# A change to a kernel

A Trainium2 kernel in raw Bass. Each change is traced through the code before it is run; then its result is given, and at the end why.

## The inputs

From the reference program:

~~~python
kernel_name = 'mk_adaln_d1_jaxref_r8_610ca8'
~~~

The reference program's inputs, by name, type and shape:

~~~text
L0_attn_hidden_states: float32 [1, 1024, 512]
L0_attn_scales_q: float32 [4, 4096]
L0_attn_scales_k: float32 [4, 1024]
L0_attn_scales_v: float32 [4, 1024]
L0_attn_scales_o: float32 [32, 512]
L0_attn_qw_q: int32 [512, 4096]
L0_attn_qw_k: int32 [512, 1024]
L0_attn_qw_v: int32 [512, 1024]
L0_attn_qw_o: int32 [4096, 512]
L0_ffn_W_gate: float16 [1792, 512]
L0_ffn_W_up: float16 [1792, 512]
L0_ffn_W_down: float16 [512, 1792]
L0_c: float32 [1, 512]
L0_wmod: float32 [512, 3072]
~~~

## The kernel

This version passes the check below. Parts that the changes do not touch are left out, as marked.

~~~python
from contextlib import ExitStack
import concourse.bass as bass
from concourse import mybir
ALU = mybir.AluOpType
ACT = mybir.ActivationFunctionType
AX = mybir.AxisListType
F32 = mybir.dt.float32
F32R = mybir.dt.float32r
BF16 = mybir.dt.bfloat16
F16 = mybir.dt.float16
I32 = mybir.dt.int32
P = 128
S, H = 1024, 512
NH, NKV, HD = 32, 8, 128
HPG = NH // NKV
M = 1792
KT = H // P
ST = S // P
QB = 512
NB = S // QB
TPB = QB // P
UNITS = NB * HPG
TILES = UNITS * TPB
JOBS = 2 + 2 * HPG
JWK, JWV, JWQ, JWO = 0, 1, 2, 2 + HPG
SCALE = float(HD) ** -0.5
EPS = 1e-5
# ... lines 28 to 30 left out
def f32(ap):
    return ap.bitcast(F32)
class Allocator:
    def __init__(self, nc, ctx):
# ... lines 35 to 148 stand in the diff
        sbuf, psum, sem = al.sbuf, al.psum, al.sem
# ... lines 150 to 159 stand in the diff
        w_full = sbuf("w_full", [P, 2, H])
        qT_hi, qT_lo = sbuf("qT_hi", [P, 2, QB], F32R), sbuf("qT_lo", [P, 2, QB], F32R)
        swapped, roped = sbuf("swapped", [P, QB]), sbuf("roped", [P, QB])
        cosed, sined = sbuf("cosed", [P, QB]), sbuf("sined", [P, QB])
# ... lines 164 to 179 stand in the diff
        k_proj, k_swapped, k_cos, k_sin, k_roped, k_hi_done, k_lo_done = (
            sem(n) for n in ("k_proj", "k_swapped", "k_cos", "k_sin", "k_roped", "k_hi_done", "k_lo_done"))
        v_proj, v_copied, v_turned, v_hi_done, v_lo_done = (
            sem(n) for n in ("v_proj", "v_copied", "v_turned", "v_hi_done", "v_lo_done"))
        q_proj, q_swapped, q_cos, q_sin, q_roped, q_hi_done, q_lo_done = (
            sem(n) for n in ("q_proj", "q_swapped", "q_cos", "q_sin", "q_roped", "q_hi_done", "q_lo_done"))
        scores_ready, max_ready, probs_ready = sem("scores_ready"), sem("max_ready"), sem("probs_ready")
        turn_ready, turn_hi, turn_lo = sem("turn_ready"), sem("turn_hi"), sem("turn_lo")
        recip_ready, r_stored, r_loaded = sem("recip_ready"), sem("r_stored"), sem("r_loaded")
        ctx_ready, ctx_scaled, ctx_hi_done, ctx_lo_done = (
            sem(n) for n in ("ctx_ready", "ctx_scaled", "ctx_hi_done", "ctx_lo_done"))
        out_ready, out_added = sem("out_ready"), sem("out_added")
        block = ctx.enter_context(nc.Block())
# ... lines 193 to 201 left out
        AHEAD = JWO
# ... lines 203 to 246 left out
        KEYS, VALUES = [ps[:, 0, :], ps[:, 1, :]], [ps[:, 2, :], ps[:, 3, :]]
        VTURN = ps[:, 4:6, :].rearrange("p a n -> p (a n)")
        @block.sync
        def _(sp):
            def load_job(g, k, slot):
                sp.dma_start(w_int[:, slot, :], wjobs[g, k]).then_inc(w_loaded[slot], 16)
                sp.dma_start(w_scale[:, slot, :], sjobs[g, k].partition_broadcast(P)).then_inc(w_loaded[slot], 16)
            def spread_recip(g, u, loads):
                sp.wait_ge(recip_ready, g * UNITS + u + 1)
                sp.dma_start(r_scratch[u % 2].rearrange("(t p) -> p t", p=P), row_recip[:, u % 2, :],
                             allow_slow_non_contiguous=True).then_inc(r_stored, 16)
                for job in loads:
# ... lines 259 to 265 stand in the diff
                if k == 1:
                    sp.dma_start(cosT[:, :], cos_dram).then_inc(tables_loaded, 16)
                    sp.dma_start(sinT[:, :], sin_dram).then_inc(tables_loaded, 16)
            for g, k, number, slot in all_jobs(0, False)[:2]:
                sp.wait_ge(w_dequant, number - 1)
                load_job(g, k, slot)
            def body(g, first, last):
                jobs = [(x[0], x[1]) for x in all_jobs(g, last)[2:]]
                if not last:
                    jobs += [(g + 1, JWO), (g + 1, JWO + 1)]
                for u in range(UNITS):
# ... lines 277 to 289 stand in the diff
                pool.tensor_tensor(lo, w_full[:, slot, :], f32(hi), ALU.subtract).then_inc(w_lo_done, 1)
            def q_add(unit):
                pool.wait_ge(q_sin, unit + 1)
                pool.tensor_tensor(roped[:, :], cosed[:, :], sined[:, :], ALU.add).then_inc(q_roped, 1)
            def ctx_lo_part(g, u):
# ... lines 295 to 301 stand in the diff
                for u in range(UNITS):
                    if not (last and u == UNITS - 1):
# ... lines 304 to 317 left out
        def _(act):
            def w_hi(number, k, slot):
                act.wait_ge(w_dequant, number + 1)
                act.copy(w_parts(k)[0], w_full[:, slot, :]).then_inc(w_hi_done, 1)
# ... lines 322 to 339 left out
            def k_swap(g, half):
                act.wait_ge(k_proj, g * NB + half + 1)
                if half:
                    act.wait_ge(k_sin, g * NB + half)
                swap_halves(KEYS[half]).then_inc(k_swapped, 1)
            def k_hi(g, half):
                act.wait_ge(k_roped, g * NB + half + 1)
                act.copy(kT_hi[:, half * QB:(half + 1) * QB], roped_k[:, half, :]).then_inc(k_hi_done, 1)
            def v_copy(g, half):
                act.wait_ge(v_proj, g * NB + half + 1)
                act.copy(vT[:, half * QB:(half + 1) * QB], VALUES[half]).then_inc(v_copied, 1)
# ... lines 351 to 357 stand in the diff
            k_swap(0, 1)
            k_hi(0, 1)
            v_copy(0, 0)
            v_copy(0, 1)
            q_swap(0, CTX)
            v_hi_part(0)
            q_hi(0, 0)
            def body(g, first, last):
                for n in range(TILES):
# ... lines 367 to 375 left out
                    if 2 <= t < 2 + len(jobs):
                        _, k, number, slot = jobs[t - 2]
# ... lines 378 to 403 left out
        def _(dve):
            def dequant(g, k, number, slot, count):
                dve.wait_ge(w_loaded[slot], count * 32)
                if not (isinstance(number, int) and number < 2):
                    dve.wait_ge(w_lo_done, number - 1)
                dve.scalar_tensor_tensor(out=w_full[:, slot, :], in0=w_int[:, slot, :], scalar=-ZERO,
                                         in1=w_scale[:, slot, :], op0=ALU.add, op1=ALU.mult).then_inc(w_dequant, 1)
# ... lines 411 to 443 left out
            def turn(g, n):
                for c, j0, nj in chunks_of(n):
                    hi, lo = turned_parts(n, j0, nj)
                    dve.wait_ge(turn_hi, g * CHUNKS + c + 1)
                    dve.tensor_tensor(lo, chunk(c % 2, nj), f32(hi), ALU.subtract).then_inc(turn_lo, 1)
            def recip(g, u):
                dve.wait_ge(probs_ready, g * TILES + (u + 1) * TPB)
                dve.reciprocal(row_recip[:, u % 2, :], row_sum[:, u % 2, :]).then_inc(recip_ready, 1)
            def ctx_scale(g, u):
                dve.wait_ge(ctx_ready, g * UNITS + u + 1)
                dve.wait_ge(r_loaded, (g * UNITS + u + 1) * 16)
                dve.wait_ge(ctx_lo_done, g * UNITS + u + 1)
                dve.tensor_tensor(ctx_full[:, :], CTX, r_spread[:, u % 2, :], ALU.mult).then_inc(ctx_scaled, 1)
# ... lines 457 to 471 stand in the diff
                pending = None
                for n in range(TILES):
                    u, t = n // TPB, n % TPB
                    width = (u // HPG * TPB + t + 1) * P
                    more = not (last and u == UNITS - 1)
# ... lines 477 to 485 left out
                    if t == 0 and more:
                        q_rope(g * UNITS + u + 1, (u + 1) % UNITS, PROJ)
                    if t == 2 and more:
                        q_lo_part(g * UNITS + u + 1, u + 1)
                    jobs = jobs_in(g, u, last)
                    if 1 <= t < 1 + len(jobs):
                        gj, k, number, slot = jobs[t - 1]
                        before = sum(len(x) for x in JOBS_IN[:u]) + t - 1
# ... lines 494 to 499 stand in the diff
                if not last:
                    k_rope(g + 1, 0)
                turn(g, TILES - 2)
                if not last:
                    k_rope(g + 1, 1)
                    k_lo_part(g + 1, 0)
# ... lines 506 to 511 stand in the diff
                else:
                    for i in range(TPB):
                        out_add(NKV * ST - TPB + i, TPB + i, ps[:, i, :])
            over_groups(dve, body)
        @block.tensor
        def _(pe):
            def projected(out, w_hi, w_lo, b, tiles=range(KT)):
                c = slice(b * QB, (b + 1) * QB)
                for kt in tiles:
                    pe.matmul(out, w_hi[:, kt, :], hT_hi[:, kt, c], start=(kt == 0), stop=False)
                    pe.matmul(out, w_hi[:, kt, :], hT_lo[:, kt, c], start=False, stop=False)
                    mm = pe.matmul(out, w_lo[:, kt, :], hT_hi[:, kt, c], start=False, stop=(kt == KT - 1))
                return mm
# ... lines 525 to 553 left out
            def times_v(g, u, side):
# ... lines 555 to 563 left out
                for j in range(tiles):
# ... lines 565 to 567 left out
                    mm = pe.matmul(CTX[:, c], v_lo[:, j, :], pT_hi[:, at, c], start=False, stop=(j == tiles - 1))
                if side == 1:
                    mm.then_inc(ctx_ready, 1)
            def project_out(tt, out):
                q = slice(tt * P, (tt + 1) * P)
                for h in range(HPG):
                    pe.matmul(out, ctx_hi[:, h, q], wo_hi[h][:, :], start=(h == 0), stop=False)
                    pe.matmul(out, ctx_hi[:, h, q], wo_lo[h][:, :], start=False, stop=False)
                    mm = pe.matmul(out, ctx_lo[:, h, q], wo_hi[h][:, :], start=False, stop=(h == HPG - 1))
                mm.then_inc(out_ready, 1)
            def keys(g):
                for half in range(NB):
                    projected(KEYS[half], wk_hi, wk_lo, half).then_inc(k_proj, 1)
            def values(g, half):
                if half == 0 and not (isinstance(g, int) and g == 0):
                    pe.wait_ge(probs_ready, g * TILES)
                projected(VALUES[half], wv_hi, wv_lo, half).then_inc(v_proj, 1)
            def turn_values(g):
                pe.wait_ge(v_copied, (g + 1) * NB)
# ... lines 587 to 595 stand in the diff
            pe.wait_ge(w_lo_done, 3)
            projected(CTX, wq_hi[0], wq_lo[0], 0).then_inc(q_proj, 1)
            pe.wait_ge(w_lo_done, 4)
# ... lines 599 to 604 stand in the diff
                    u, t = n // TPB, n % TPB
                    if n + 1 < TILES:
                        scores(g, n + 1)
                    elif not last:
                        pe.wait_ge(probs_ready, g * TILES + n)
                        keys(g + 1)
# ... lines 611 to 623 left out
                    if quarters:
                        w = (u + 2) % UNITS
                        if quarters[0] == 0:
# ... lines 627 to 630 left out
                            if u + 2 >= UNITS:
                                k = JWQ + w % HPG
                                number = [x[2] for x in all_jobs(g, last) if x[1] == k][0]
                                pe.wait_ge(w_lo_done, number + 1)
                        mm = projected(PROJ, wq_hi[w % HPG], wq_lo[w % HPG], w // HPG, quarters)
                        if quarters[-1] == KT - 1:
                            mm.then_inc(q_proj, 1)
                    if n:
                        turn(g, n - 1)
# ... lines 640 to 645 stand in the diff
                times_v(g, UNITS - 1, 1)
                if not last:
# ... lines 648 to 650 left out
                else:
                    pe.wait_ge(ctx_lo_done, 1 + NKV * UNITS)
# ... lines 653 to 723 stand in the diff
        mid_hi = [sbuf(f"ffn_mid_hi{s}", [P, QB], F32R) for s in range(2)]
# ... lines 725 to 731 stand in the diff
        block = ctx.enter_context(nc.Block())
        PAIRS = MT // 2
        def over_steps(eng, body, first=0, after=None):
            for b in range(NB):
# ... lines 736 to 738 left out
                with eng.Fori(first, PAIRS - 1) as i:
# ... lines 740 to 743 left out
                if after is not None:
# ... lines 745 to 752 stand in the diff
                        return
                    i_next = 0
                else:
                    i_next = i + 1
# ... lines 757 to 767 stand in the diff
                m = b * MT + i * 2 + s
                act.wait_ge(gate_up, m + 1)
                act.activation(gated[:, s, :], ps[:, 2 * s, :], ACT.Silu).then_inc(silued, 1)
                act.wait_ge(product, m + 1)
                act.copy(mid_hi[s][:, :], mid[:, s, :]).then_inc(hi_done, 1)
            over_steps(act, body)
        @block.vector
        def _(dve):
            def cast_gu(count, s):
                dve.wait_ge(loaded[s], count * 16)
                dve.tensor_copy(w_gu[s][:, :, :].rearrange("p a n -> p (a n)"), raw[:, s, 0:2 * H]).then_inc(gu_cast, 1)
            def cast_down(s):
                dve.tensor_copy(w_down[s][:, :], raw[:, s, 2 * H:3 * H]).then_inc(down_cast, 1)
            def body(b, i, s):
                m = b * MT + i * 2 + s
                end = isinstance(i, int) and i == PAIRS - 1 and b == NB - 1
                dve.wait_ge(silued, m + 1)
                dve.tensor_tensor(mid[:, s, :], gated[:, s, :], ps[:, 2 * s + 1, :], ALU.mult).then_inc(product, 1)
                if not end:
                    cast_gu(b * PAIRS + i + 2, s)
                if not (end and s == 1):
                    if not (isinstance(m, int) and m == 0):
                        dve.wait_ge(down, m)
                    cast_down(1 - s)
                dve.wait_ge(hi_done, m + 1)
                dve.tensor_tensor(mid_lo[s][:, :], mid[:, s, :], f32(mid_hi[s][:, :]), ALU.subtract).then_inc(lo_done, 1)
            def after(b):
                dve.wait_ge(down, (b + 1) * MT)
                for t in range(TPB):
                    i = b * TPB + t
                    dve.tensor_tensor(fin[:, t, :], ps[:, 4 + t, :], gate, ALU.mult).then_inc(scaled, 1)
                    dve.wait_ge(scaled, i + 1)
                    dve.tensor_tensor(x[:, i, :], x[:, i, :], fin[:, t, :], ALU.add).then_inc(added, 1)
            cast_gu(1, 0)
            cast_gu(1, 1)
            cast_down(0)
            over_steps(dve, body, first=1, after=after)
        @block.tensor
        def _(pe):
# ... lines 807 to 819 left out
            def project_down(m, s, first=False, last=False):
                pe.wait_ge(lo_done, m + 1)
                for t in range(TPB):
                    q = slice(t * P, (t + 1) * P)
                    pe.matmul(ps[:, 4 + t, :], mid_hi[s][:, q], w_down[s][:, :], start=first, stop=False)
                    mm = pe.matmul(ps[:, 4 + t, :], mid_lo[s][:, q], w_down[s][:, :], start=False, stop=last)
# ... lines 826 to 838 left out
def build(nc, x, wmod, c, wjobs, sjobs, ffn, cos, sin, ident_dram, masks_dram, r_scratch, out):
    ctx = ExitStack()
    with ctx:
        al = Allocator(nc, ctx)
        hT_hi, hT_lo = al.sbuf("hT_hi", [P, KT, S], F32R), al.sbuf("hT_lo", [P, KT, S], F32R)
# ... lines 844 to 863 stand in the diff
    import numpy as np
    import concourse.bacc as bacc
    from concourse.bass_utils import run_bass_kernel_spmd
    def by_head(w, heads):
        return w.reshape(-1, P, heads, HD).transpose(2, 1, 0, 3).reshape(heads, P, -1)
# ... lines 869 to 875 left out
    wjobs = jobs(by_head(array(L0_attn_qw_k), NKV), by_head(array(L0_attn_qw_v), NKV),
                 by_head(array(L0_attn_qw_q), NH), array(L0_attn_qw_o).reshape(NH, HD, H))
    sjobs = jobs(scale_by_head(array(L0_attn_scales_k), NKV), scale_by_head(array(L0_attn_scales_v), NKV),
# ... lines 879 to 881 left out
    ffn = np.ascontiguousarray(np.concatenate(
# ... lines 883 to 886 left out
    cos = np.ascontiguousarray(np.concatenate([np.cos(angle), np.cos(angle)], axis=1).T.astype(np.float32))
    sin = np.ascontiguousarray(np.concatenate([-np.sin(angle), np.sin(angle)], axis=1).T.astype(np.float32))
    bf16 = mybir.dt.np(BF16)
    masks = np.zeros((P, 2, P), bf16)
# ... lines 891 to 897 left out
    r_scratch = nc.dram_tensor("r_scratch", (2, QB), F32, kind="Internal").ap()
# ... lines 899 to 903 left out
~~~

## The check

Each version is built for the chip and then run in the instruction-level simulator with its race detector on. The run must end, and the outputs must be finite and agree with the reference within bounds. A version can fail by a data race, a semaphore race, a deadlock, NaN or inf, wrong values, a read of memory that it has not written, or a refusal by the build. The simulator fills memory that was never written with NaN and refuses most reads of bytes that still belong to an earlier tile. The race detector takes semaphore waits and drains, with what follows from them, as order. Queue order serves between TensorE's matmuls and transposes, except in the row-tile case below; on another engine it does not order a compute instruction's write after an earlier compute instruction's read, whatever the distance. It also counts as data races, when nothing orders them, two engines on one PSUM bank and 32-partition quadrant, reads included; two matmuls from different row tiles of one tiling mode into one bank and quadrant; and two Pool instructions in which different Q7 cores both read or both write the same 16 partitions, the cores being counted from each operand's start partition. A wait on an engine's compute instruction covers its earlier compute instructions. Most reads of SBUF or PSUM bytes last written under another tensor's name are refused, padding included.

## Change 1, to the kernel above

~~~diff
--- before.py
+++ after.py
@@ -35,114 +35,88 @@
         self.nc, self.ctx = nc, ctx
     def sbuf(self, name, shape, dt=F32):
         return self.ctx.enter_context(self.nc.sbuf_tensor(name, shape, dt))
+    def sbuf_shared(self, name, shape, shared_shape=None):
+        with self.nc.sbuf_tensor(name + "_place", shared_shape or shape, F32) as place:
+            pass
+        return self.sbuf(name, shape, F32R), place
     def psum(self, name, shape, dt=F32):
         return self.ctx.enter_context(self.nc.psum_tensor(name, shape, dt))
     def sem(self, name):
         return self.ctx.enter_context(self.nc.semaphore(name))
-def normalise_phase(nc, tag, x_dram, x_sb, wmod_dram, c_dram, ident, hT_hi, hT_lo):
-    ctx = ExitStack()
-    with ctx:
-        al = Allocator(nc, ctx)
-        sbuf, psum, sem = al.sbuf, al.psum, (lambda n: al.sem(tag + n))
-        wmod = sbuf(tag + "wmod", [P, KT, 2 * H])
-        c_col, c_silu = sbuf(tag + "c_col", [P, KT]), sbuf(tag + "c_silu", [P, KT])
-        mod, scale1 = sbuf(tag + "mod", [P, 2 * KT]), sbuf(tag + "scale1", [P, KT])
-        x = x_sb if x_sb is not None else sbuf(tag + "x", [P, ST, H])
-        stats, mv = sbuf(tag + "stats", [P, ST, 6]), sbuf(tag + "mv", [P, ST, 2])
-        std, rstd = sbuf(tag + "std", [P, ST]), sbuf(tag + "rstd", [P, ST])
-        xn = sbuf(tag + "xn", [P, ST, H])
-        z = sbuf(tag + "z", [P, 2, QB])
-        ps_mod, ps_t = psum(tag + "ps_mod", [P, 512]), psum(tag + "ps_t", [P, 2, 512])
-        mod_loaded, silu_done, mod_ready, mod_copied = (sem(n) for n in ("mod_loaded", "silu_done", "mod_ready",
-                                                                         "mod_copied"))
-        x_loaded = [sem(f"x_loaded{b}") for b in range(NB)]
-        stats_done, aggr_done, var_done, std_done, rstd_done, xn_done = (
-            sem(n) for n in ("stats_done", "aggr_done", "var_done", "std_done", "rstd_done", "xn_done"))
-        turned, modulated, hi_done, lo_done = (sem(n) for n in ("turned", "modulated", "hi_done", "lo_done"))
-        block = ctx.enter_context(nc.Block())
-        @block.sync
-        def _(sp):
-            if x_sb is None:
-                for b in range(NB):
-                    sp.dma_start(x[:, b * TPB:(b + 1) * TPB, :],
-                                 x_dram[b * QB:(b + 1) * QB, :].rearrange("(t p) n -> p t n", p=P))\
-                        .then_inc(x_loaded[b], 16)
-        @block.gpsimd
-        def _(pool):
-            pool.dma_start(c_col[:, :], c_dram).then_inc(mod_loaded, 16)
-            pool.dma_start(wmod[:, :, :], wmod_dram.rearrange("(t p) n -> p t n", p=P)).then_inc(mod_loaded, 16)
-        @block.vector
-        def _(dve):
-            for b in range(NB):
-                tiles = range(b * TPB, (b + 1) * TPB)
-                if x_sb is None:
-                    dve.wait_ge(x_loaded[b], 16)
-                for i in tiles:
-                    dve.bn_stats(stats[:, i, :], x[:, i, :]).then_inc(stats_done, 1)
-                for i in tiles:
-                    dve.wait_ge(stats_done, i + 1)
-                    dve.bn_aggr(mv[:, i, :], stats[:, i, :]).then_inc(aggr_done, 1)
-                half = slice(b * TPB, (b + 1) * TPB)
-                dve.wait_ge(aggr_done, (b + 1) * TPB)
-                dve.tensor_scalar(std[:, half], mv[:, half, 1], EPS, None, ALU.add).then_inc(var_done, 1)
-                dve.wait_ge(std_done, b + 1)
-                dve.reciprocal(rstd[:, half], std[:, half]).then_inc(rstd_done, 1)
-                dve.wait_ge(rstd_done, b + 1)
-                for i in tiles:
-                    dve.tensor_scalar(xn[:, i, :], x[:, i, :], mv[:, i, 0:1], rstd[:, i:i + 1],
-                                      ALU.subtract, ALU.mult).then_inc(xn_done, 1)
-            dve.wait_ge(mod_ready, 1)
-            dve.tensor_copy(mod[:, :], ps_mod[:, 0:2 * KT]).then_inc(mod_copied, 1)
-            dve.tensor_scalar(scale1[:, :], ps_mod[:, KT:2 * KT], 1.0, None, ALU.add).then_inc(mod_copied, 1)
-            for n in range(NB * KT):
-                b, kt = n // KT, n % KT
-                c = slice(b * QB, (b + 1) * QB)
-                dve.wait_ge(hi_done, n + 1)
-                dve.tensor_tensor(hT_lo[:, kt, c], z[:, n % 2, :], f32(hT_hi[:, kt, c]),
-                                  ALU.subtract).then_inc(lo_done, 1)
-        @block.scalar
-        def _(act):
-            for b in range(NB):
-                half = slice(b * TPB, (b + 1) * TPB)
-                act.wait_ge(var_done, b + 1)
-                act.activation(std[:, half], std[:, half], ACT.Sqrt).then_inc(std_done, 1)
-            act.wait_ge(mod_loaded, 32)
-            act.activation(c_silu[:, :], c_col[:, :], ACT.Silu).then_inc(silu_done, 1)
-            act.wait_ge(mod_copied, 2)
-            for n in range(NB * KT):
-                b, kt = n // KT, n % KT
-                act.wait_ge(turned, n + 1)
-                if n >= 2:
-                    act.wait_ge(lo_done, n - 1)
-                act.activation(z[:, n % 2, :], ps_t[:, n % 2, :], ACT.Identity, bias=mod[:, kt:kt + 1],
-                               scale=scale1[:, kt:kt + 1]).then_inc(modulated, 1)
-                act.wait_ge(modulated, n + 1)
-                act.copy(hT_hi[:, kt, b * QB:(b + 1) * QB], z[:, n % 2, :]).then_inc(hi_done, 1)
-        @block.tensor
-        def _(pe):
-            pe.wait_ge(silu_done, 1)
-            for j in range(2 * KT):
-                for kt in range(KT):
-                    mm = pe.matmul(ps_mod[:, j:j + 1], wmod[:, kt, j * P:(j + 1) * P], c_silu[:, kt:kt + 1],
-                                   start=(kt == 0), stop=(kt == KT - 1))
-            mm.then_inc(mod_ready, 1)
-            for n in range(NB * KT):
-                b, kt = n // KT, n % KT
-                if kt == 0:
-                    pe.wait_ge(xn_done, (b + 1) * TPB)
-                if n >= 2:
-                    pe.wait_ge(modulated, n - 1)
-                for t in range(TPB):
-                    mm = pe.transpose(ps_t[:, n % 2, t * P:(t + 1) * P], xn[:, b * TPB + t, kt * P:(kt + 1) * P],
-                                      ident[:, :])
-                mm.then_inc(turned, 1)
+class Normalise:
+    def __init__(self, nc, al, tag, x, xn, z, banks, shift, scale1, ident, hT_hi, hT_lo):
+        self.nc, self.x, self.xn, self.z, self.banks, self.shift, self.scale1 = nc, x, xn, z, banks, shift, scale1
+        self.ident, self.hT_hi, self.hT_lo = ident, hT_hi, hT_lo
+        self.stats, self.mv = al.sbuf(tag + "stats", [P, ST, 6]), al.sbuf(tag + "mv", [P, ST, 2])
+        self.var, self.std = al.sbuf(tag + "var", [P, ST]), al.sbuf(tag + "std", [P, ST])
+        self.rstd, self.fix = al.sbuf(tag + "rstd", [P, ST]), al.sbuf(tag + "fix", [P, ST])
+        (self.stats_done, self.aggr_done, self.var_done, self.std_done, self.rstd_done, self.xn_done, self.turned,
+         self.modulated, self.hi_done, self.lo_done) = (
+            al.sem(tag + n) for n in ("stats_done", "aggr_done", "var_done", "std_done", "rstd_done", "xn_done",
+                                      "turned", "modulated", "hi_done", "lo_done"))
+    def tokens_dve(self, dve, b):
+        x, mv, var, std, rstd, fix = self.x, self.mv, self.var, self.std, self.rstd, self.fix
+        tiles, half = range(b * TPB, (b + 1) * TPB), slice(b * TPB, (b + 1) * TPB)
+        for i in tiles:
+            dve.bn_stats(self.stats[:, i, :], x[:, i, :]).then_inc(self.stats_done, 1)
+        for i in tiles:
+            dve.wait_ge(self.stats_done, i + 1)
+            dve.bn_aggr(mv[:, i, :], self.stats[:, i, :]).then_inc(self.aggr_done, 1)
+        dve.wait_ge(self.aggr_done, (b + 1) * TPB)
+        dve.tensor_scalar(var[:, half], mv[:, half, 1], EPS, None, ALU.add).then_inc(self.var_done, 1)
+        step = 5 * b
+        dve.wait_ge(self.std_done, b + 1)
+        dve.reciprocal(rstd[:, half], std[:, half]).then_inc(self.rstd_done, 1)
+        dve.wait_ge(self.rstd_done, step + 1)
+        dve.tensor_tensor(fix[:, half], rstd[:, half], rstd[:, half], ALU.mult).then_inc(self.rstd_done, 1)
+        dve.wait_ge(self.rstd_done, step + 2)
+        dve.tensor_tensor(fix[:, half], fix[:, half], var[:, half], ALU.mult).then_inc(self.rstd_done, 1)
+        dve.wait_ge(self.rstd_done, step + 3)
+        dve.tensor_scalar(fix[:, half], fix[:, half], -0.5, 1.5, ALU.mult, ALU.add).then_inc(self.rstd_done, 1)
+        dve.wait_ge(self.rstd_done, step + 4)
+        dve.tensor_tensor(rstd[:, half], rstd[:, half], fix[:, half], ALU.mult).then_inc(self.rstd_done, 1)
+        dve.wait_ge(self.rstd_done, step + 5)
+        for i in tiles:
+            dve.tensor_scalar(self.xn[:, i, :], x[:, i, :], mv[:, i, 0:1], rstd[:, i:i + 1],
+                              ALU.subtract, ALU.mult).then_inc(self.xn_done, 1)
+    def root_act(self, act, b):
+        half = slice(b * TPB, (b + 1) * TPB)
+        act.wait_ge(self.var_done, b + 1)
+        act.activation(self.std[:, half], self.var[:, half], ACT.Sqrt).then_inc(self.std_done, 1)
+    def piece_pe(self, pe, n):
+        b, kt = n // KT, n % KT
+        if kt == 0:
+            pe.wait_ge(self.xn_done, (b + 1) * TPB)
+        if n >= 2:
+            pe.wait_ge(self.modulated, n - 1)
+        for t in range(TPB):
+            mm = pe.transpose(self.banks[n % 2][:, t * P:(t + 1) * P],
+                              self.xn[:, b * TPB + t, kt * P:(kt + 1) * P], self.ident[:, :])
+        mm.then_inc(self.turned, 1)
+    def piece_act(self, act, n):
+        b, kt = n // KT, n % KT
+        act.wait_ge(self.turned, n + 1)
+        if n >= 2:
+            act.wait_ge(self.lo_done, n - 1)
+        act.activation(self.z[:, n % 2, :], self.banks[n % 2], ACT.Identity, bias=self.shift[:, kt:kt + 1],
+                       scale=self.scale1[:, kt:kt + 1]).then_inc(self.modulated, 1)
+        act.wait_ge(self.modulated, n + 1)
+        act.copy(self.hT_hi[:, kt, b * QB:(b + 1) * QB], self.z[:, n % 2, :]).then_inc(self.hi_done, 1)
+    def piece_lo(self, eng, n):
+        b, kt = n // KT, n % KT
+        c = slice(b * QB, (b + 1) * QB)
+        eng.wait_ge(self.hi_done, n + 1)
+        eng.tensor_tensor(self.hT_lo[:, kt, c], self.z[:, n % 2, :], f32(self.hT_hi[:, kt, c]),
+                          ALU.subtract).then_inc(self.lo_done, 1)
 def chunks_of(n):
     b, t = n // (HPG * TPB), n % TPB
     first = n if b == 0 else HPG * TPB + 2 * (n - HPG * TPB)
     width = b * TPB + t + 1
     return [(first + k, TPB * k, min(TPB, width - TPB * k)) for k in range(b + 1)]
 CHUNKS = HPG * TPB * 3
-def attention_phase(nc, hT_hi, hT_lo, acc, ident, identb, maskb, wjobs, sjobs, cos_dram, sin_dram, r_scratch):
+def attention_phase(nc, hT_hi, hT_lo, acc, ident, masks, pT_hi, pT_lo, x, mod_cols, x_again, x_dram, wmod_dram, c_dram,
+                    wjobs, sjobs, cos_dram, sin_dram, ident_dram, masks_dram, r_scratch):
+    identb, maskb = masks[:, 0, :], masks[:, 1, :]
     ctx = ExitStack()
     with ctx:
         al = Allocator(nc, ctx)
@@ -150,10 +124,11 @@
         cosT, sinT = sbuf("cosT", [P, S]), sbuf("sinT", [P, S])
         kT_hi, kT_lo = sbuf("kT_hi", [P, S], F32R), sbuf("kT_lo", [P, S], F32R)
         v_hi, v_lo = sbuf("v_hi", [P, ST, HD], F32R), sbuf("v_lo", [P, ST, HD], F32R)
-        wk_hi, wk_lo = sbuf("wk_hi", [P, KT, HD], F32R), sbuf("wk_lo", [P, KT, HD], F32R)
-        wv_hi, wv_lo = sbuf("wv_hi", [P, KT, HD], F32R), sbuf("wv_lo", [P, KT, HD], F32R)
-        wq_hi = [sbuf(f"wq_hi{h}", [P, KT, HD], F32R) for h in range(HPG)]
-        wq_lo = [sbuf(f"wq_lo{h}", [P, KT, HD], F32R) for h in range(HPG)]
+        kv_parts = [al.sbuf_shared(n, [P, KT, HD], [P, H]) for n in ("wk_hi", "wk_lo", "wv_hi", "wv_lo")]
+        q_parts = [[al.sbuf_shared(f"wq_{n}{h}", [P, KT, HD], [P, H]) for n in ("hi", "lo")] for h in range(HPG)]
+        (wk_hi, wk_lo, wv_hi, wv_lo), kv_places = [x[0] for x in kv_parts], [x[1] for x in kv_parts]
+        wq_hi, wq_lo = [x[0][0] for x in q_parts], [x[1][0] for x in q_parts]
+        q_places = [[part[1] for x in q_parts[h:h + 2] for part in x] for h in (0, 2)]
         wo_hi = [sbuf(f"wo_hi{h}", [P, H], F32R) for h in range(HPG)]
         wo_lo = [sbuf(f"wo_lo{h}", [P, H], F32R) for h in range(HPG)]
         w_int, w_scale = sbuf("w_int", [P, 2, H], I32), sbuf("w_scale", [P, 2, H])
@@ -164,16 +139,33 @@
         probs = sbuf("probs", [P, 2, S])
         vT = probs[:, 0, :]
         roped_k = sbuf("roped_k", [P, NB, QB])
-        pT_hi, pT_lo = sbuf("pT_hi", [P, ST, QB], F32R), sbuf("pT_lo", [P, ST, QB], F32R)
-        ctx_hi, ctx_lo = sbuf("ctx_hi", [P, HPG, QB], F32R), sbuf("ctx_lo", [P, HPG, QB], F32R)
+        (ctx_hi, w_shift), (ctx_lo, w_scale1) = (al.sbuf_shared(n, [P, HPG, QB]) for n in ("ctx_hi", "ctx_lo"))
         ctx_full = sbuf("ctx_full", [P, QB])
         r_spread = sbuf("r_spread", [P, 2, QB])
         neg_max = sbuf("neg_max", [P, 2])
+        mod_sign, mod_mag = sbuf("mod_sign", [P, 2 * KT]), sbuf("mod_mag", [P, 2 * KT])
         row_sum = sbuf("row_sum", [P, 2, TPB])
         row_recip = sbuf("row_recip", [P, 2, TPB])
         ps = psum("ps", [P, 8, 512])
         SCORES = [ps[:, 0:2, :].rearrange("p a n -> p (a n)"), ps[:, 2:4, :].rearrange("p a n -> p (a n)")]
         TURN, CTX, PROJ = [ps[:, 4, :], ps[:, 5, :]], ps[:, 6, :], ps[:, 7, :]
+        xn = acc
+        z = probs[:, 0, :].rearrange("p (a n) -> p a n", n=QB)
+        mod1_rows = probs[:, 1, :].rearrange("p (a n) -> p a n", n=H)
+        c_col, c_silu, ones = sbuf("c_col", [P, KT]), sbuf("c_silu", [P, KT]), sbuf("ones", [P, 1])
+        mod1 = sbuf("mod1", [P, 2 * KT])
+        norm = Normalise(nc, al, "n1_", x, xn, z, TURN, mod1[:, 0:KT], mod1[:, KT:2 * KT], ident, hT_hi, hT_lo)
+        MOD2 = [(2, kv_places, roped_k[:, 0, :]),
+                (5, kv_places, roped_k[:, 1, :]),
+                (3, q_places[0], w_scale[:, 0, :]),
+                (4, q_places[1], w_scale[:, 1, :])]
+        MOD2_LOAD, MOD2_SUM = (0, 3, 4, 5), (2, 4, 6, 7)
+        c_loaded, consts_loaded, wmod_loaded = sem("c_loaded"), sem("consts_loaded"), sem("wmod_loaded")
+        x_loaded = [sem(f"x_loaded{b}") for b in range(NB)]
+        silu_done, ones_ready = sem("silu_done"), sem("ones_ready")
+        mod1_sums, mod1_ready, mod1_copied = sem("mod1_sums"), sem("mod1_ready"), sem("mod1_copied")
+        mod2_loaded, mod2_sums, mod2_ready, mod2_steps = (
+            sem(n) for n in ("mod2_loaded", "mod2_sums", "mod2_ready", "mod2_steps"))
         tables_loaded = sem("tables_loaded")
         w_loaded = [sem("w_loaded0"), sem("w_loaded1")]
         w_dequant, w_hi_done, w_lo_done = sem("w_dequant"), sem("w_hi_done"), sem("w_lo_done")
@@ -259,7 +251,24 @@
                     load_job(*job)
                 sp.wait_ge(r_stored, (g * UNITS + u + 1) * 16)
                 sp.dma_start(r_spread[:, u % 2, :], r_scratch[u % 2].partition_broadcast(P)).then_inc(r_loaded, 16)
-            for k in range(AHEAD):
+            def load_x(b, loaded):
+                sp.dma_start(x[:, b * TPB:(b + 1) * TPB, :],
+                             x_dram[b * QB:(b + 1) * QB, :].rearrange("(t p) n -> p t n", p=P)).then_inc(loaded[b], 16)
+            def load_mod2(j):
+                col, places, _ = MOD2[j]
+                for kt in range(KT):
+                    sp.dma_start(places[kt][:, :], wmod_dram[kt * P:(kt + 1) * P, col * H:(col + 1) * H])\
+                        .then_inc(mod2_loaded, 16)
+            sp.dma_start(c_col[:, :], c_dram).then_inc(c_loaded, 16)
+            load_x(0, x_loaded)
+            for j, w in enumerate((w_shift, w_scale1)):
+                sp.dma_start(w[:, :, :], wmod_dram[:, j * H:(j + 1) * H].rearrange("(t p) n -> p t n", p=P))\
+                    .then_inc(wmod_loaded, 16)
+            sp.dma_start(ident[:, :], ident_dram).then_inc(consts_loaded, 16)
+            load_job(0, 0, 0)
+            load_x(1, x_loaded)
+            sp.dma_start(masks[:, :, :], masks_dram).then_inc(consts_loaded, 16)
+            for k in range(1, AHEAD):
                 if k >= 2:
                     sp.wait_ge(w_dequant, k - 1)
                 load_job(0, k, k % 2)
@@ -277,13 +286,23 @@
                     done = jobs_in(g, u, last)
                     loads = [(*jobs.pop(0), x[3]) for x in done if jobs]
                     spread_recip(g, u, loads)
+                    if last and u in MOD2_LOAD:
+                        j = MOD2_LOAD.index(u)
+                        if j == 0:
+                            sp.wait_ge(v_proj, NKV * NB)
+                        elif j == 1:
+                            sp.wait_ge(mod2_sums, KT)
+                        else:
+                            sp.wait_ge(q_proj, g * UNITS + HPG + 2 * (j - 1))
+                        load_mod2(j)
+                if last:
+                    sp.wait_ge(ctx_ready, NKV * UNITS)
+                    for b in range(NB):
+                        load_x(b, x_again)
             over_groups(sp, body)
         @block.gpsimd
         def _(pool):
-            pool.memset(f32(pT_hi[:, 5, 0:P]), 0.0)
-            pool.memset(f32(pT_lo[:, 5, 0:P]), 0.0)
-            pool.memset(f32(pT_hi[:, 7, 2 * P:3 * P]), 0.0)
-            pool.memset(f32(pT_lo[:, 7, 2 * P:3 * P]), 0.0).then_inc(ctx_lo_done, 1)
+            pool.memset(ones[:, :], 1.0).then_inc(ones_ready, 1)
             def w_lo(number, k, slot):
                 hi, lo = w_parts(k)
                 pool.wait_ge(w_hi_done, number + 1)
@@ -295,7 +314,18 @@
                 pool.wait_ge(ctx_hi_done, g * UNITS + u + 1)
                 pool.tensor_tensor(ctx_lo[:, u % HPG, :], ctx_full[:, :], f32(ctx_hi[:, u % HPG, :]),
                                    ALU.subtract).then_inc(ctx_lo_done, 1)
-            for k in range(AHEAD):
+            w_lo(0, 0, 0)
+            for n in range(KT):
+                norm.piece_lo(pool, n)
+            w_lo(1, 1, 1)
+            for n in range(KT, NB * KT):
+                norm.piece_lo(pool, n)
+            pool.memset(acc[:, :, :], 0.0).then_inc(out_added, 1)
+            pool.memset(f32(pT_hi[:, 5, 0:P]), 0.0)
+            pool.memset(f32(pT_lo[:, 5, 0:P]), 0.0)
+            pool.memset(f32(pT_hi[:, 7, 2 * P:3 * P]), 0.0)
+            pool.memset(f32(pT_lo[:, 7, 2 * P:3 * P]), 0.0).then_inc(ctx_lo_done, 1)
+            for k in range(2, AHEAD):
                 w_lo(k, k, k % 2)
             q_add(0)
             def body(g, first, last):
@@ -351,7 +381,18 @@
             def v_hi_part(g):
                 act.wait_ge(v_turned, g + 1)
                 act.copy(v_hi[:, :, :].rearrange("p t d -> p (t d)"), VTURN).then_inc(v_hi_done, 1)
-            for k in range(AHEAD):
+            act.wait_ge(c_loaded, 16)
+            act.activation(c_silu[:, :], c_col[:, :], ACT.Silu).then_inc(silu_done, 1)
+            norm.root_act(act, 0)
+            w_hi(0, 0, 0)
+            norm.root_act(act, 1)
+            act.wait_ge(mod1_copied, 2)
+            for n in range(KT):
+                norm.piece_act(act, n)
+            w_hi(1, 1, 1)
+            for n in range(KT, NB * KT):
+                norm.piece_act(act, n)
+            for k in range(2, AHEAD):
                 w_hi(k, k, k % 2)
             k_swap(0, 0)
             k_hi(0, 0)
@@ -457,15 +498,53 @@
             def out_add(number, tile, src):
                 dve.wait_ge(out_ready, number + 1)
                 dve.tensor_tensor(acc[:, tile, :], src, acc[:, tile, :], ALU.add).then_inc(out_added, 1)
-            dve.memset(acc[:, :, :], 0.0).then_inc(out_added, 1)
-            dve.wait_ge(out_added, 1)
-            for k in range(AHEAD):
+            def weigh(rows, kt, total, sums, count):
+                if kt == 0:
+                    dve.tensor_scalar(total, rows, c_silu[:, kt:kt + 1], None, ALU.mult).then_inc(sums, 1)
+                else:
+                    dve.wait_ge(sums, count)
+                    dve.scalar_tensor_tensor(out=total, in0=rows, scalar=c_silu[:, kt:kt + 1], in1=total,
+                                             op0=ALU.mult, op1=ALU.add).then_inc(sums, 1)
+            def mod2_sum(j, kt):
+                _, places, total = MOD2[j]
+                dve.wait_ge(mod2_loaded, 16 * (j + 1) * KT)
+                weigh(places[kt][:, :], kt, total, mod2_sums, j * KT + kt)
+            def mod2_columns():
+                gates, rest = slice(0, 2 * KT), slice(2 * KT, 3 * KT)
+                dve.wait_ge(mod2_ready, 1)
+                dve.tensor_scalar(mod_sign[:, :], PROJ[:, gates], 0.0, 2.0, ALU.is_ge, ALU.mult).then_inc(mod2_steps, 1)
+                dve.tensor_scalar(mod_mag[:, :], PROJ[:, gates], -1.0, None, ALU.mult).then_inc(mod2_steps, 1)
+                dve.tensor_copy(mod_cols[:, rest], PROJ[:, rest]).then_inc(mod2_steps, 1)
+                dve.tensor_scalar(mod_cols[:, 3 * KT:4 * KT], PROJ[:, 3 * KT:4 * KT], 1.0, None,
+                                  ALU.add).then_inc(mod2_steps, 1)
+                dve.wait_ge(mod2_steps, 4)
+                dve.tensor_tensor(mod_mag[:, :], mod_mag[:, :], PROJ[:, gates], ALU.max).then_inc(mod2_steps, 1)
+                dve.wait_ge(mod2_steps, 5)
+                dve.tensor_scalar(mod_mag[:, :], mod_mag[:, :], 0.25, None, ALU.max).then_inc(mod2_steps, 1)
+                dve.wait_ge(mod2_steps, 6)
+                dve.scalar_tensor_tensor(out=mod_cols[:, gates], in0=mod_sign[:, :], scalar=-1.0, in1=mod_mag[:, :],
+                                         op0=ALU.add, op1=ALU.mult).then_inc(mod2_steps, 1)
+            dve.wait_ge(x_loaded[0], 16)
+            norm.tokens_dve(dve, 0)
+            dequant(0, 0, 0, 0, 1)
+            dve.wait_ge(silu_done, 1)
+            dve.wait_ge(wmod_loaded, 32)
+            for kt in range(KT):
+                for j, w in enumerate((w_shift, w_scale1)):
+                    weigh(w[:, kt, :], kt, mod1_rows[:, j, :], mod1_sums, 2 * kt + j - 1)
+            dve.wait_ge(mod1_ready, 1)
+            dve.tensor_copy(mod1[:, 0:KT], CTX[:, 0:KT]).then_inc(mod1_copied, 1)
+            dve.tensor_scalar(mod1[:, KT:2 * KT], CTX[:, KT:2 * KT], 1.0, None, ALU.add).then_inc(mod1_copied, 1)
+            dve.wait_ge(x_loaded[1], 16)
+            norm.tokens_dve(dve, 1)
+            for k in range(1, AHEAD):
                 dequant(0, k, k, k % 2, k // 2 + 1)
             dve.wait_ge(tables_loaded, 32)
             for half in range(NB):
                 k_rope(0, half)
                 k_lo_part(0, half)
             q_rope(0, 0, CTX, first=True)
+            dve.wait_ge(out_added, 1)
             v_lo_part(0)
             q_lo_part(0, 0)
             def body(g, first, last):
@@ -494,6 +573,8 @@
                         dequant(gj, k, number, slot, AHEAD // 2 + g * (JOBS // 2) + before // 2 + 1)
                     if t == 3 and u:
                         ctx_scale(g, u - 1)
+                    if last and u in MOD2_SUM:
+                        mod2_sum(MOD2_SUM.index(u), t)
                     if n >= 2:
                         turn(g, n - 2)
                 recip(g, UNITS - 1)
@@ -506,6 +587,8 @@
                 turn(g, TILES - 1)
                 if not last:
                     k_lo_part(g + 1, 1)
+                if last:
+                    mod2_columns()
                 ctx_scale(g, UNITS - 1)
                 if not last:
                     v_lo_part(g + 1)
@@ -587,9 +670,25 @@
                 for j in range(ST):
                     mm = pe.transpose(VTURN[:, j * P:(j + 1) * P], vT[:, j * P:(j + 1) * P], ident[:, :])
                 mm.then_inc(v_turned, 1)
-            pe.wait_ge(ctx_lo_done, 1)
+            def mod_columns(out, sums, ready):
+                for j, rows in enumerate(sums):
+                    for kt in range(KT):
+                        mm = pe.matmul(out[:, j * KT + kt:j * KT + kt + 1], rows[:, kt * P:(kt + 1) * P], ones[:, :],
+                                       start=True, stop=True)
+                mm.then_inc(ready, 1)
+            pe.wait_ge(ones_ready, 1)
+            pe.wait_ge(mod1_sums, 2 * KT)
+            mod_columns(CTX, [mod1_rows[:, j, :] for j in range(2)], mod1_ready)
+            pe.wait_ge(consts_loaded, 32)
+            for n in range(KT + 2):
+                norm.piece_pe(pe, n)
             pe.wait_ge(w_lo_done, 1)
-            keys(0)
+            pe.wait_ge(norm.lo_done, KT)
+            projected(KEYS[0], wk_hi, wk_lo, 0).then_inc(k_proj, 1)
+            for n in range(KT + 2, NB * KT):
+                norm.piece_pe(pe, n)
+            pe.wait_ge(norm.lo_done, NB * KT)
+            projected(KEYS[1], wk_hi, wk_lo, 1).then_inc(k_proj, 1)
             pe.wait_ge(w_lo_done, 2)
             values(0, 0)
             values(0, 1)
@@ -599,6 +698,7 @@
             projected(PROJ, wq_hi[1], wq_lo[1], 0).then_inc(q_proj, 1)
             turn_values(0)
             pe.wait_ge(w_lo_done, AHEAD)
+            pe.wait_ge(ctx_lo_done, 1)
             scores(0, 0)
             def body(g, first, last):
                 for n in range(TILES):
@@ -640,6 +740,10 @@
                 if not last:
                     values(g + 1, 0)
                 turn(g, TILES - 1)
+                if last:
+                    pe.wait_ge(mod2_sums, len(MOD2) * KT)
+                    pe.wait_ge(out_added, 1 + g * ST + TPB)
+                    mod_columns(PROJ, [total for _, _, total in MOD2], mod2_ready)
                 times_v(g, UNITS - 1, 0)
                 if not last:
                     values(g + 1, 1)
@@ -653,71 +757,62 @@
                     for i in range(TPB):
                         project_out(i, ps[:, i, :])
             over_groups(pe, body)
-def residual_phase(nc, tag, acc, gate, x_dram):
+def residual_phase(nc, acc, x, x_loaded, mod_cols, gates, ident, hT_hi, hT_lo, raw, raw_loaded, ffn_dram):
     ctx = ExitStack()
     with ctx:
         al = Allocator(nc, ctx)
-        xin = al.sbuf(tag + "xin", [P, ST, H])
-        x_loaded, scaled, added = al.sem(tag + "x_loaded"), al.sem(tag + "scaled"), al.sem(tag + "added")
+        xn, z = al.sbuf("n2_xn", [P, ST, H]), al.sbuf("n2_z", [P, 2, QB])
+        ps = al.psum("n2_ps", [P, 4, 512])
+        norm = Normalise(nc, al, "n2_", acc, xn, z, [ps[:, 0, :], ps[:, 1, :]], mod_cols[:, 2 * KT:3 * KT],
+                         mod_cols[:, 3 * KT:4 * KT], ident, hT_hi, hT_lo)
+        gate_ready, gate_copied, scaled, added = (al.sem(n) for n in ("gate_ready", "gate_copied", "r_scaled", "r_added"))
         block = ctx.enter_context(nc.Block())
         @block.sync
         def _(sp):
-            sp.dma_start(xin[:, :, :], x_dram.rearrange("(t p) n -> p t n", p=P)).then_inc(x_loaded, 16)
+            for s in range(2):
+                sp.dma_start(raw[:, s, :], ffn_dram[s]).then_inc(raw_loaded[s], 16)
+        @block.tensor
+        def _(pe):
+            for j in range(2):
+                for kt in range(KT):
+                    col = mod_cols[:, j * KT + kt:j * KT + kt + 1]
+                    mm = pe.matmul(ps[:, 2 + j, kt * P:(kt + 1) * P], col.to_broadcast([P, P]), ident[:, :],
+                                   start=True, stop=True)
+                mm.then_inc(gate_ready, 1)
+            for n in range(NB * KT):
+                norm.piece_pe(pe, n)
+        @block.scalar
+        def _(act):
+            for j in range(2):
+                act.wait_ge(gate_ready, j + 1)
+                act.copy(gates[:, j, :], ps[:, 2 + j, :]).then_inc(gate_copied, 1)
+            norm.root_act(act, 0)
+            for n in range(KT):
+                norm.piece_act(act, n)
+            norm.root_act(act, 1)
+            for n in range(KT, NB * KT):
+                norm.piece_act(act, n)
         @block.vector
         def _(dve):
-            for i in range(ST):
-                dve.tensor_tensor(acc[:, i, :], acc[:, i, :], gate, ALU.mult).then_inc(scaled, 1)
-                if i == 0:
-                    dve.wait_ge(x_loaded, 16)
-                dve.wait_ge(scaled, i + 1)
-                dve.tensor_tensor(acc[:, i, :], acc[:, i, :], xin[:, i, :], ALU.add).then_inc(added, 1)
-            dve.wait_ge(added, ST)
-def gate_phase(nc, gates, wga_dram, wgb_dram, c_dram):
-    ctx = ExitStack()
-    with ctx:
-        al = Allocator(nc, ctx)
-        wgate = al.sbuf("g_w", [P, KT, 2 * H])
-        c_col, c_silu = al.sbuf("g_c", [P, KT]), al.sbuf("g_silu", [P, KT])
-        sign, mag = al.sbuf("g_sign", [P, 2, H]), al.sbuf("g_mag", [P, 2, H])
-        ps_g = al.psum("g_ps", [P, 2, 512])
-        loaded, silu_done, ready, step = (al.sem("g_" + n) for n in ("loaded", "silu_done", "ready", "step"))
-        block = ctx.enter_context(nc.Block())
-        @block.sync
-        def _(sp):
-            sp.dma_start(c_col[:, :], c_dram).then_inc(loaded, 16)
-            for i, w in enumerate((wga_dram, wgb_dram)):
-                sp.dma_start(wgate[:, :, i * H:(i + 1) * H], w.rearrange("(t p) n -> p t n", p=P)).then_inc(loaded, 16)
-        @block.scalar
-        def _(act):
-            act.wait_ge(loaded, 48)
-            act.activation(c_silu[:, :], c_col[:, :], ACT.Silu).then_inc(silu_done, 1)
-        @block.tensor
-        def _(pe):
-            pe.wait_ge(silu_done, 1)
-            for i in range(2):
-                for kt in range(KT):
-                    mm = pe.matmul(ps_g[:, i, :], c_silu[:, kt:kt + 1].to_broadcast([P, P]),
-                                   wgate[:, kt, i * H:(i + 1) * H], start=(kt == 0), stop=(kt == KT - 1))
-            mm.then_inc(ready, 1)
-        @block.vector
-        def _(dve):
-            dve.wait_ge(ready, 1)
-            dve.tensor_scalar(sign[:, :, :], ps_g[:, :, :], 0.0, 2.0, ALU.is_ge, ALU.mult).then_inc(step, 1)
-            dve.tensor_scalar(mag[:, :, :], ps_g[:, :, :], -1.0, None, ALU.mult).then_inc(step, 1)
-            dve.wait_ge(step, 2)
-            dve.tensor_tensor(mag[:, :, :], mag[:, :, :], ps_g[:, :, :], ALU.max).then_inc(step, 1)
-            dve.wait_ge(step, 3)
-            dve.tensor_scalar(mag[:, :, :], mag[:, :, :], 0.25, None, ALU.max).then_inc(step, 1)
-            dve.wait_ge(step, 4)
-            dve.scalar_tensor_tensor(out=gates[:, :, :], in0=sign[:, :, :], scalar=-1.0, in1=mag[:, :, :],
-                                     op0=ALU.add, op1=ALU.mult).then_inc(step, 1)
-            dve.wait_ge(step, 5)
-def ffn_phase(nc, hT_hi, hT_lo, x, gate, ffn_dram, out_dram):
+            dve.wait_ge(gate_copied, 1)
+            for b in range(NB):
+                for i in range(b * TPB, (b + 1) * TPB):
+                    dve.tensor_tensor(acc[:, i, :], acc[:, i, :], gates[:, 0, :], ALU.mult).then_inc(scaled, 1)
+                dve.wait_ge(x_loaded[b], 16)
+                for i in range(b * TPB, (b + 1) * TPB):
+                    dve.wait_ge(scaled, i + 1)
+                    dve.tensor_tensor(acc[:, i, :], acc[:, i, :], x[:, i, :], ALU.add).then_inc(added, 1)
+                dve.wait_ge(added, (b + 1) * TPB)
+                norm.tokens_dve(dve, b)
+        @block.gpsimd
+        def _(pool):
+            for n in range(NB * KT):
+                norm.piece_lo(pool, n)
+def ffn_phase(nc, hT_hi, hT_lo, x, gate, raw, loaded, ffn_dram, out_dram):
     ctx = ExitStack()
     with ctx:
         al = Allocator(nc, ctx)
         sbuf, psum, sem = al.sbuf, al.psum, (lambda n: al.sem("ffn_" + n))
-        raw = sbuf("ffn_raw", [P, 2, 3 * H], F16)
         w_gu = [sbuf(f"ffn_w_gu{s}", [P, 2 * KT, P], F32R) for s in range(2)]
         w_down = [sbuf(f"ffn_w_down{s}", [P, H], F32R) for s in range(2)]
         gated, mid = sbuf("ffn_gated", [P, 2, QB]), sbuf("ffn_mid", [P, 2, QB])
@@ -725,7 +820,6 @@
         mid_lo = [sbuf(f"ffn_mid_lo{s}", [P, QB], F32R) for s in range(2)]
         fin = sbuf("ffn_fin", [P, TPB, H])
         ps = psum("ffn_ps", [P, 8, 512])
-        loaded = [sem("loaded0"), sem("loaded1")]
         gu_cast, down_cast, gate_up, silued, product, hi_done, lo_done, down = (
             sem(n) for n in ("gu_cast", "down_cast", "gate_up", "silued", "product", "hi_done", "lo_done", "down"))
         scaled, added, stored = sem("scaled"), sem("added"), sem("stored")
@@ -745,8 +839,6 @@
                     after(b)
         @block.sync
         def _(sp):
-            for s in range(2):
-                sp.dma_start(raw[:, s, :], ffn_dram[s]).then_inc(loaded[s], 16)
             def body(b, i, s):
                 if isinstance(i, int):
                     if b == NB - 1:
@@ -757,11 +849,10 @@
                 sp.wait_ge(down_cast, b * MT + i * 2 + s + 1)
                 sp.dma_start(raw[:, s, :], ffn_dram[i_next * 2 + s]).then_inc(loaded[s], 16)
             over_steps(sp, body)
-            for b in range(NB):
-                sp.wait_ge(added, (b + 1) * TPB)
-                sp.dma_start(out_dram[b * QB:(b + 1) * QB, :].rearrange("(t p) n -> p t n", p=P),
-                             x[:, b * TPB:(b + 1) * TPB, :]).then_inc(stored, 16)
-            sp.wait_ge(stored, 16 * NB)
+            for i in range(ST):
+                sp.wait_ge(added, i + 1)
+                sp.dma_start(out_dram[i * P:(i + 1) * P, :], x[:, i, :]).then_inc(stored, 16)
+            sp.wait_ge(stored, 16 * ST)
         @block.scalar
         def _(act):
             def body(b, i, s):
@@ -844,20 +935,17 @@
         acc = al.sbuf("acc", [P, ST, H])
         ident = al.sbuf("ident", [P, P])
         masks = al.sbuf("masks", [P, 2, P], BF16)
-        consts_loaded = al.sem("consts_loaded")
-        with nc.Block() as block:
-            @block.sync
-            def _(sp):
-                sp.dma_start(ident[:, :], ident_dram).then_inc(consts_loaded, 16)
-                sp.dma_start(masks[:, :, :], masks_dram).then_inc(consts_loaded, 16)
-                sp.wait_ge(consts_loaded, 32)
-        normalise_phase(nc, "n1_", x, None, wmod[:, 0:2 * H], c, ident, hT_hi, hT_lo)
-        attention_phase(nc, hT_hi, hT_lo, acc, ident, masks[:, 0, :], masks[:, 1, :], wjobs, sjobs, cos, sin, r_scratch)
+        mod_cols = al.sbuf("mod_cols", [P, 4 * KT])
+        (pT_hi, x_place), pT_lo = al.sbuf_shared("pT_hi", [P, ST, QB]), al.sbuf("pT_lo", [P, ST, QB], F32R)
+        x_again = [al.sem(f"x_again{b}") for b in range(NB)]
+        attention_phase(nc, hT_hi, hT_lo, acc, ident, masks, pT_hi, pT_lo, x_place, mod_cols, x_again, x, wmod, c,
+                        wjobs, sjobs, cos, sin, ident_dram, masks_dram, r_scratch)
         gates = al.sbuf("gates", [P, 2, H])
-        gate_phase(nc, gates, wmod[:, 2 * H:3 * H], wmod[:, 5 * H:6 * H], c)
-        residual_phase(nc, "r1_", acc, gates[:, 0, :], x)
-        normalise_phase(nc, "n2_", None, acc, wmod[:, 3 * H:5 * H], c, ident, hT_hi, hT_lo)
-        ffn_phase(nc, hT_hi, hT_lo, acc, gates[:, 1, :], ffn, out)
+        raw = al.sbuf("raw", [P, 2, 3 * H], F16)
+        raw_loaded = [al.sem("raw_loaded0"), al.sem("raw_loaded1")]
+        residual_phase(nc, acc, x_place, x_again, mod_cols, gates, ident, hT_hi, hT_lo,
+                       raw, raw_loaded, ffn)
+        ffn_phase(nc, hT_hi, hT_lo, acc, gates[:, 1, :], raw, raw_loaded, ffn, out)
 def kernel(L0_attn_hidden_states, L0_attn_scales_q, L0_attn_scales_k, L0_attn_scales_v, L0_attn_scales_o,
            L0_attn_qw_q, L0_attn_qw_k, L0_attn_qw_v, L0_attn_qw_o, L0_ffn_W_gate, L0_ffn_W_up, L0_ffn_W_down,
            L0_c, L0_wmod):
~~~

### Trace

**Step 1. The hunks.**
- `sbuf_shared` opens an F32 tensor, closes it, and opens an F32R tensor over it.
- `Normalise` replaces `normalise_phase`: `var`, `std`, `rstd`, `fix`, ten semaphores.
- Attention: places over wk/wv/wq, ctx_hi/ctx_lo and pT_hi; xn = acc; z = probs[:,0]; mod1_rows = probs[:,1]; MOD2 tables; new load and sum semaphores.
- SP: x, wmod, constants and MOD2 loads, x reloaded at the end.
- Pool: ones, `piece_lo`, later memsets. ACT: silu, roots, pieces.
- DVE: tokens, weigh, mod2_sum, mod2_columns. PE: mod_columns, pieces, keys split.
- Residual phase: gate broadcast, residual add, second normalisation. `gate_phase` goes.
- FFN: raw and its semaphores come from outside; stores go per tile. `build`: constants block removed.

**Step 2. Sizes and names of the places.** wk_hi is [P,4,128] F32R, 2048 bytes; its place [P,512] F32 is 2048 bytes. pT_hi is 8·512 words, as is x. DMA writes `places[kt]` and DVE reads `places[kt]`, the same name. x is written and read through `x_place`. Pool then writes `pT_hi` itself. No read crosses names in the printed lines.

**Step 3. Is x still being read when Pool memsets pT_hi[:,5]?** Pool first passes hi_done 8, which needs turned 8, which needs xn_done 8, the last read of x. The same chain covers `pool.memset(acc)`, since acc is xn and PE's transposes finish before turned 8. DVE waits `out_added, 1` before it uses acc. Ordered.

**Step 4. Normalisation counters.** rstd_done gets 5 increments per half; waits are 5b+1..5b+5, so 1..5 and 6..10. Pieces: n=2 needs modulated 1, n=7 needs modulated 6; the ACT write of z[n%2] needs lo_done n-1. PE issues n=0..5 before KEYS[0]. n=4 needs xn_done 8, so DVE must finish tokens(1), whose std_done 2 comes from `root_act(act, 1)`, placed before ACT waits for mod1_copied. Piece n=4 follows `w_hi(1,1,1)`, which needs w_dequant 2. DVE reaches it after tokens(1), and number<2 skips the w_lo wait. There is no cycle.

**Step 5. z against vT, and the banks.** v_copy writes vT after v_proj, which PE issues after `pe.wait_ge(norm.lo_done, NB * KT)`; Pool's reads of z are done. Pieces use banks 4 and 5, KEYS[0] bank 0, mod1 bank 6. DVE's reads of bank 6 precede mod1_copied, then modulated, then PE's next write of CTX. VTURN comes after v_copied. No collision appears.

**Step 6. mod1 sums.** Increments go j0=1, j1=2, and so on. kt=1, j=0 waits 1; kt=1, j=1 waits 2; kt=3, j=1 waits 6. Each total's previous write is the awaited one. PE waits 8. The product with `ones` sums over partitions, and column j*KT+kt holds rows kt*P and up. Each output is a single matmul with start=True, so clearing the bank's bits loses no data, as the Trainium skill's PSUM page states.

**Step 7. Overwritten weights in the last group (g=7).** Load j=0 waits v_proj 16, after all wk/wv readers. j=1 waits mod2_sums 4. j=2 overwrites wq 0 and 1 and waits q_proj 56+6=62, covering unit 5. j=3 waits 64, covering unit 7. roped_k was read by k_lo_part, behind k_lo_done. Its wait in the scores code is left out. w_scale's final jobs are in left-out lists.

**Step 8. Which increments meet mod2_loaded?** All sixteen DMAs use one semaphore: `.then_inc(mod2_loaded, 16)`. DVE waits `16 * (j + 1) * KT`: 64, 128, 192, 256.
- MOD2_LOAD is u = 0,3,4,5, and each load follows `spread_recip(g, u)`, which waits recip_ready 56+u+1.
- MOD2_SUM is u = 2,4,6,7.
- The recip call inside the DVE loop is left out, but `recip(g, UNITS - 1)` follows the loop. So recip(u-1) falls within unit u, and its lines come before mod2_sum in the iteration.

j=1: its loads need recip(3), issued in unit 4. mod2_sum(1,0) waits 128 at u=4, t=0. This progresses only if recip(3) is issued at t=0 ahead of it. A later t would deadlock. The call waits on probs of the previous tile, so t=0 is natural.

**Step 9. With recip at t=0, can a load be in flight beside a lower wait?**
- j=0: wait 64. j=1's loads need mod2_sums 4, issued after it. Clean.
- j=1: wait 128 in unit 4. j=2's loads need recip(4) in unit 5, after the waits. Clean.
- j=2: the loads go out after recip(4). The wait for 192 is at u=6, t=0. j=3's loads need recip(5), which DVE issues at u=6, t=0 ahead of `mod2_sum(2, 0)`, and q_proj 64, which PE's projections give around unit 5. SP's waits between are recip_ready, r_stored and q_proj; none covers j=2's mod2_loaded increments.

So SP may issue j=3's four DMAs while DVE stands at 192. The value is 128 plus parts of j=2's 64 and j=3's 64. The Trainium skill's DMA page says completion is not FIFO per issuing engine, and that two DMAs in flight on one semaphore can let a wait pass before the earlier one has landed. 192 can then be met by different increments, with wq_hi0's place still partly unlanded. Several other streams split theirs: x_loaded[b], x_again[b], w_loaded[slot], raw_loaded[s]. Nothing printed closes this one.

**Step 10. j=3.** Wait 256 is the total, so it is exact.

**Step 11. mod2_columns and the tail.** PE waits mod2_sums 16 and out_added 61, then writes PROJ. DVE waits mod2_ready, does its four first steps, then waits 4, 5, 6. Each instruction has at most one PSUM input. Column groups 2,5,3,4 match gates, shift and scale+1. ctx_scale follows mod2_columns, and PE gives mod2_ready before times_v; no cycle. The x reload waits ctx_ready 64, after PE's last read of pT_hi; DVE's reads precede turn_lo, which PE needs.

**Step 12. Residual and FFN.** Gate broadcasts use banks 2 and 3, transposes 0 and 1. acc is scaled, then x_again[b] is awaited, then added, then tokens. ACT's root(1) sits after pieces 0..3, which need only half 0. raw is loaded once per slot with its own semaphore. Stores are awaited at the full 128. These hold.

**Step 13. Weighing.** The one open place is mod2_loaded at 192 in the last group. It depends on recip's left-out place: at t=0 the wait is ambiguous, at a later t step 8 deadlocks. The first is likelier. The forecast is a semaphore race. The doubt is whether the detector takes DMAs issued on one queue as ordered.

Verdict before the run: it fails with a semaphore race (chance of passing: 40 in 100).

### Result

The version passed the check.

## Why change 1 passed

A near version failed with a data race:

~~~text
RaceCondition: Single-core race (core 0)
WRITE(wq_hi3_place) without proper synchronization with prior op READ(wq_hi3) which is PE instruction #6180, but this WRITE is only synchronized with PE instructions through #6171. The current op is SDMA packets on HWDGE queue of SP (qSPDynamicHW) engines 0,1,2,3,4,5,6,7,8,9,10,11,12,13,14,15 (#307 on engine 0).
Prior Instruction I-5844 :  PE Matmult out=[dt.float32@ps_set+3584:[[4096, 128], [1, 512]]] in=[dt.float32r@hT_lo_set+512:[[4096, 128], [1, 512]], dt.float32r@wq_hi3_set:[[512, 128], [1, 128]]] start_tensor_calc=False stop_tensor_calc=False tile_size=(128, 128) tile_position=(0, 0) 
[cut]
~~~

From that version to this one:

~~~diff
--- before.py
+++ after.py
@@ -294,5 +294,5 @@
                             sp.wait_ge(mod2_sums, KT)
                         else:
-                            sp.wait_ge(q_proj, g * UNITS + u + 2)
+                            sp.wait_ge(q_proj, g * UNITS + HPG + 2 * (j - 1))
                         load_mod2(j)
                 if last:
~~~

The easiest place to break is the reuse of the wq weights as landing space for `wmod` in the last group. `MOD2[3]` loads into `q_places[1]`, which lies over `wq_hi2`, `wq_lo2`, `wq_hi3` and `wq_lo3`. Unit 7's projection is their last reader. With g = 7 it raises `q_proj` to 64. The passing line `g * UNITS + HPG + 2 * (j - 1)` gives 62 for j = 2 (unit 5 projected, so heads 0 and 1 are finished) and 64 for j = 3 (unit 7 projected, so heads 2 and 3 are finished).

The near version waited `g * UNITS + u + 2`. `MOD2_LOAD` gives u = 4 and 5, so the waits are 62 and 63. The first is the same; the second covers only unit 6. The message names that gap: WRITE(`wq_hi3_place`) against PE's READ(`wq_hi3`), a matmul into `ps_set+3584`, which is bank 7, `PROJ`.

The deciding rule comes from the check and the message: the DMA's wait must cover the last read of the same bytes, whatever name they carry. The index must therefore follow the head being overwritten, not the unit in which the load is issued.

On a chip. No chip run of this version is shown, and a pass in the simulator leaves that open.

The trace in hindsight. Step 9 went wrong. It said of SP's waits that "none covers j=2's mod2_loaded increments". Before the j = 3 loads, `spread_recip(g, 5, ...)` issues the `r_scratch` store behind the j = 2 loads on the same queue, then runs `sp.wait_ge(r_stored, (g * UNITS + u + 1) * 16)`. Store and loads have 128 partitions outermost, so each should use all 16 SDMA engines. The Trainium skill's DMA page says a semaphore increment is a strongly ordered write that lands after every earlier write of its engine. The full `r_stored` count therefore implies that j = 2's data and increments have landed, and 192 cannot be met by j = 3's. The trace cited the warning that completion is not FIFO without asking which engines the intervening store uses. That this is how the detector reached its pass is likely, not shown.

The deadlock alternative of steps 8 and 13 is absent from the simulated run. Step 7 computed 62 and 64 correctly and closed the real risk.

To carry over. When DMA batches share one semaphore, check whether a waited DMA issued between them on the same queue uses the same engines before calling a lower wait ambiguous. When a load reuses a weight's bytes, count its wait to that weight's last reader.
